# Four-deep buffering of the pair-output loads in the final combine, and finer start conditions for the first neighbour matmuls

A Trainium2 kernel in raw Bass, reviewed for correctness before it was run.

## The reference

~~~python
import numpy as np
import jax
import jax.numpy as jnp
def _softmax(x, axis=-1):
    return jax.nn.softmax(x, axis=axis)
def _gelu(x):
    return jax.nn.gelu(x, approximate=True)
def _silu(x):
    return jax.nn.silu(x)
def _sigmoid(x):
    return jax.nn.sigmoid(x)
def _layernorm(x, axis=-1, eps=1e-05):
    m = jnp.mean(x, axis=axis, keepdims=True)
    v = jnp.var(x, axis=axis, keepdims=True)
    return (x - m) / jnp.sqrt(v + eps)
def _scatter_add(tgt, idx, src, axis=0):
    return tgt.at[idx].add(src)
def _segment_sum(src, seg, n):
    return jax.ops.segment_sum(src, seg, n)
kernel_name = 'mk_adj_ffn_d1_adj_r2_445327'
def setup_inputs(seed: int=0):
    np.random.seed(seed)
    _w = jnp.asarray
    def _rec_inputs():
        import jax
        import jax.numpy as jnp
        _gk = jax.random.key(seed)
        x = -0.0002928 + 1 * jax.random.normal(jax.random.fold_in(_gk, 1), (4096, 256), jnp.float32)
        _a = jax.random.bernoulli(jax.random.fold_in(_gk, 2), 0.00390625, (4096, 4096))
        _a = jnp.logical_or(_a, jnp.swapaxes(_a, -1, -2))
        _a = jnp.logical_or(_a, jnp.eye(4096, dtype=bool))
        adj = _a.astype(jnp.int32)
        return (x, adj)
    x, adj = _rec_inputs()
    def _L0_gnn_setup():
        import jax, jax.numpy as jnp
        import numpy as np
        N, D_IN, D_OUT = (4096, 256, 256)
        key = jax.random.key(seed)
        ks = jax.random.split(key, 8)
        scale_in = 1.0 / np.sqrt(D_IN)
        scale_cat = 1.0 / np.sqrt(2 * D_OUT)
        return {'x': jax.random.normal(ks[0], (N, D_IN), dtype=jnp.float32), 'adj': jax.random.randint(ks[1], (N, N), 0, 2, dtype=jnp.int32), 'W_self': jax.random.uniform(ks[2], (D_IN, D_OUT), jnp.float32, -scale_in, scale_in), 'b_self': jax.random.uniform(ks[3], (D_OUT,), jnp.float32, -scale_in, scale_in), 'W_nb': jax.random.uniform(ks[4], (D_IN, D_OUT), jnp.float32, -scale_in, scale_in), 'b_nb': jax.random.uniform(ks[5], (D_OUT,), jnp.float32, -scale_in, scale_in), 'W_comb': jax.random.uniform(ks[6], (2 * D_OUT, D_OUT), jnp.float32, -scale_cat, scale_cat), 'b_comb': jax.random.uniform(ks[7], (D_OUT,), jnp.float32, -scale_cat, scale_cat)}
    _L0_gnn_all = _L0_gnn_setup()
    _L0_gnn_in = {k: v for k, v in _L0_gnn_all.items() if k in ('W_self', 'b_self', 'W_nb', 'b_nb', 'W_comb', 'b_comb')}
    del _L0_gnn_all
    def _L0_ffn_setup():
        import jax, jax.numpy as jnp
        import numpy as np
        B, T, D = (4, 1024, 256)
        E, H, K = (8, 256, 2)
        key = jax.random.key(seed)
        ks = jax.random.split(key, 8)
        s_in = 1.0 / np.sqrt(D)
        s_h = 1.0 / np.sqrt(H)
        return {'x': jax.random.normal(ks[0], (B, T, D), dtype=jnp.float32), 'Wg': jax.random.uniform(ks[1], (D, E), jnp.float32, -s_in, s_in), 'bg': jax.random.uniform(ks[2], (E,), jnp.float32, -s_in, s_in), 'W1': jax.random.uniform(ks[3], (E, D, H), jnp.float32, -s_in, s_in), 'b1': jax.random.uniform(ks[4], (E, H), jnp.float32, -s_in, s_in), 'W2': jax.random.uniform(ks[5], (E, H, H), jnp.float32, -s_h, s_h), 'b2': jax.random.uniform(ks[6], (E, H), jnp.float32, -s_h, s_h)}
    _L0_ffn_all = _L0_ffn_setup()
    _L0_ffn_in = {k: v for k, v in _L0_ffn_all.items() if k in ('Wg', 'bg', 'W1', 'b1', 'W2', 'b2')}
    del _L0_ffn_all
    return {'x': x, 'adj': adj, 'L0_gnn_W_self': _L0_gnn_in['W_self'], 'L0_gnn_b_self': _L0_gnn_in['b_self'], 'L0_gnn_W_nb': _L0_gnn_in['W_nb'], 'L0_gnn_b_nb': _L0_gnn_in['b_nb'], 'L0_gnn_W_comb': _L0_gnn_in['W_comb'], 'L0_gnn_b_comb': _L0_gnn_in['b_comb'], 'L0_ffn_Wg': _L0_ffn_in['Wg'], 'L0_ffn_bg': _L0_ffn_in['bg'], 'L0_ffn_W1': _L0_ffn_in['W1'], 'L0_ffn_b1': _L0_ffn_in['b1'], 'L0_ffn_W2': _L0_ffn_in['W2'], 'L0_ffn_b2': _L0_ffn_in['b2']}
def reference(x, adj, L0_gnn_W_self, L0_gnn_b_self, L0_gnn_W_nb, L0_gnn_b_nb, L0_gnn_W_comb, L0_gnn_b_comb, L0_ffn_Wg, L0_ffn_bg, L0_ffn_W1, L0_ffn_b1, L0_ffn_W2, L0_ffn_b2):
    import jax
    import jax.numpy as jnp
    def _L0_gnn_ref(x, adj, W_self, b_self, W_nb, b_nb, W_comb, b_comb):
        import jax, jax.numpy as jnp
        import numpy as np
        N, D_IN, D_OUT = (4096, 256, 256)
        mask = (adj > 0).astype(x.dtype)
        deg = jnp.sum(mask, axis=1, keepdims=True)
        agg = mask @ x / jnp.maximum(deg, 1.0)
        self_f = x @ W_self + b_self
        nb_f = agg @ W_nb + b_nb
        combined = jnp.concatenate([self_f, nb_f], axis=-1)
        out = combined @ W_comb + b_comb
        return jax.nn.relu(out)
    def _L0_ffn_ref(x, Wg, bg, W1, b1, W2, b2):
        import jax, jax.numpy as jnp
        import numpy as np
        B, T, D = (4, 1024, 256)
        E, H, K = (8, 256, 2)
        Bx, Tx, Dx = x.shape
        xf = x.reshape(-1, Dx)
        logits = xf @ Wg + bg
        topk_scores, topk_idx = jax.lax.top_k(logits, K)
        topk_w = jax.nn.softmax(topk_scores, axis=-1)
        h = jax.nn.gelu(jnp.einsum('nd,edh->neh', xf, W1) + b1, approximate=False)
        y = jnp.einsum('neh,ehf->nef', h, W2) + b2
        sel = jnp.take_along_axis(y, topk_idx[:, :, None], axis=1)
        out = jnp.sum(topk_w[:, :, None] * sel, axis=1)
        return out.reshape(Bx, Tx, -1)
    x = x + _L0_gnn_ref(_layernorm(x, axis=-1), adj, L0_gnn_W_self, L0_gnn_b_self, L0_gnn_W_nb, L0_gnn_b_nb, L0_gnn_W_comb, L0_gnn_b_comb)
    x = x + _L0_ffn_ref(_layernorm(x, axis=-1)[None], L0_ffn_Wg, L0_ffn_bg, L0_ffn_W1, L0_ffn_b1, L0_ffn_W2, L0_ffn_b2)[0]
    return x
_drawn_inputs = setup_inputs
def setup_inputs(seed=0):
    import zlib
    import numpy as np
    out = dict(_drawn_inputs(seed))
    spreads = {}
    factors = {'L0_gnn_b_self': 4.018, 'L0_gnn_b_nb': 3.623, 'L0_ffn_b1': 6.471}
    for name, (base, spread) in spreads.items():
        noise = np.random.default_rng([zlib.crc32(name.encode()), seed]).standard_normal(out[name].shape)
        drawn = base * np.exp(spread * noise) if base else spread * noise
        out[name] = jnp.asarray(drawn.astype(out[name].dtype))
    for name, factor in factors.items():
        out[name] = (out[name] * factor).astype(out[name].dtype)
    return out
~~~

## The kernel before

This version passed the check below.

Parts that the change does not touch are left out, as marked.

~~~python
from contextlib import ExitStack
import concourse.bass as bass
from concourse import mybir
ALU = mybir.AluOpType
ACT = mybir.ActivationFunctionType
AX = mybir.AxisListType
F32 = mybir.dt.float32
F16 = mybir.dt.float16
F8 = mybir.dt.float8e4
I32 = mybir.dt.int32
U32 = mybir.dt.uint32
RED = bass.bass_isa.ReduceOp
P = 128
Q = 32
G = P // Q
EPS = 1e-5
XS = 2.0 ** 11
def gnn_moe_kernel(nc, x, adj, W_self, b_self, W_nb, b_nb, W_comb, b_comb, Wg, bg, W1, b1, W2, b2, out):
    N, D = x.shape
    E, _, H = W1.shape
    NT = N // P
    B = 4
    NG = NT // B
    KT = D // P
    NQ = N // G
    TT = 2 * P
    CAP = N + TT
    ET = -(-((2 * N + E * (TT - 1)) // TT) // B) * B
    DUM = ET - 2 * N // TT
    RW = 2 * D + 4
    assert D == H == 2 * P and N % (G * P) == 0 and E == 8 and B == 4
    xs_dram = nc.dram_tensor("dispatched", (E * CAP + DUM * TT, RW), F16, kind="Internal").ap()
    yp_dram = nc.dram_tensor("pair_out", (2 * N, D), F32, kind="Internal").ap()
    x_v = x.rearrange("(g k c e) d -> g k c (e d)", g=G, k=NG, c=Q, e=B)
    out_v = out.rearrange("(g k c e) d -> g k c (e d)", g=G, k=NG, c=Q, e=B)
    adj_v = adj.rearrange("(b k r e) (g j) -> k e g r b j", b=G, k=NG, r=Q, e=B, g=G)
    yp_v = yp_dram[0:2 * N, :].rearrange("(g k c e) d -> g k c (e d)", g=G, k=NG, c=Q, e=2 * B)
    with ExitStack() as ctx:
        def sb(name, shape, dt):
            return ctx.enter_context(nc.sbuf_tensor(name, shape, dt))
        def sem(name):
            return ctx.enter_context(nc.semaphore(name))
        bank = [ctx.enter_context(nc.psum_tensor(f"bank{i}", [P, 512], F32)) for i in range(8)]
# ... lines 44 to 50 left out
        lbank, rbank, tbank = bank[4:6], bank[7], bank[6]
        x_sb = sb("x_sb", [P, NT, D], F32)
        rows = sb("rows", [P, NT * RW], F16)
        row16 = rows[:, :].rearrange("p (t d) -> p t d", t=NT)
# ... lines 55 to 57 left out
        z_hi = z_flat[:, :].rearrange("p (t d) -> p t d", t=NT)
        z_lo = sb("z_lo", [P, NT, D], F16)
        stage = sb("stage", [P, 4, 2, NQ], I32)
        mask = sb("mask", [P, 2, G, NQ], F8)
        maskT = sb("maskT", [P, 4, G * NQ], F8)
        w12 = sb("w12", [P, E, 2, 2, KT, H], F16)
        wst = sb("wst", [P, 2, KT, H], F32)
# ... lines 65 to 105 left out
        wden = sb("wden", [P, NT], F32)
        wts = sb("wts", [P, 2, NT], F32)
        fmx = sb("fmx", [P, 2], F32)
        fmr = sb("fmr", [P, 2], F32)
# ... lines 110 to 142 left out
            return setup_mem[:, cuts[0] - n:cuts[0]]
        wraw = cut_setup(4 * KT * D).rearrange("p (w t n) -> p w t n", w=4, t=KT)
        wT = cut_setup(2 * KT * D).rearrange("p (w t n) -> p w t n", w=2, t=KT)
        wsum = cut_setup(2 * KT * D).rearrange("p (t n) -> p t n", t=KT)
        bbig = cut_setup(2 * KT * P).rearrange("p (w t n) -> p w t n", w=2, t=KT)
        wf = cut_setup(2 * KT * D).bitcast(F16).rearrange("p (q t n) -> p q t n", q=2, t=KT)
        hl = cut_setup(4 * D).bitcast(F16).rearrange("p (a n) -> p a n", a=4)
        b2_bc = z_flat[:, :].bitcast(F32)[:, 0:E * H].rearrange("p (e n) -> p e n", e=E)
        ring = stage[:, :, :, :].rearrange("p a b c -> p (a b c)").bitcast(F32)
        def cut(n):
            cuts[1] += n
            assert cuts[1] <= 8 * NQ
            return ring[:, cuts[1] - n:cuts[1]]
        R = 4
        erow = cut(R * RW).bitcast(F16).rearrange("p (a s n) -> p a s n", a=R, s=2)
        erow32 = ring[:, 0:R * RW].bitcast(I32).rearrange("p (a s n) -> p a s n", a=R, s=2)
        ehid = cut(2 * TT * KT).rearrange("p (a t n) -> p a t n", a=2, t=KT)
        ehl = cut(2 * TT * KT).bitcast(F16).rearrange("p (a q t n) -> p a q t n", a=2, q=2, t=KT)
        exT = cut(2 * TT * KT).bitcast(F16).rearrange("p (a q n) -> p a (q n)", a=2, q=4)
        tge = cut(ET * E).rearrange("p (t e) -> p t e", t=ET)
        tgc = cut(ET * E).rearrange("p (t e) -> p t e", t=ET)
        cmpq = cut(E * N // TT).rearrange("p (e q) -> p e q", e=E)
        ysb = self_sb[:, 0:2 * R, 0:D].rearrange("p (a s) n -> p a s n", s=2)
        yin = z_lo[:, :, :].rearrange("p t n -> p (t n)").bitcast(F32).rearrange("p (a e k n) -> p a e k n", a=2, e=B, k=2)
        tp16 = [b_[:, 0:2 * P].bitcast(F16) for b_ in tps]
        etp16 = [b_[:, :].bitcast(F16) for b_ in tps]
        mask32 = [mask[:, i].rearrange("p b j -> p (b j)").bitcast(U32).rearrange("p (b k w) -> p b k w", b=G, k=NG) for i in range(2)]
        maskT32 = [maskT[:, i].bitcast(U32).rearrange("p (k b w) -> p b k w", b=G, k=NG) for i in range(4)]
        maskT8 = [maskT[:, i].rearrange("p (k m e) -> p k m e", k=NG, e=B) for i in range(4)]
        s_w, s_small, s_b12 = sem("weights_loaded"), sem("small_loaded"), sem("expert_biases_loaded")
        s_x = [sem("x0_loaded"), sem("x1_loaded"), sem("x2_loaded"), sem("x_rest_loaded")]
        s_iot, s_b2 = sem("table_iotas"), sem("b2_loaded")
        s_io, s_cst, s_idt, s_pad = sem("iotas"), sem("constants"), sem("identity"), sem("pad_rows")
        s_wtp, s_wtc, s_fold, s_wsum = sem("weights_transposed"), sem("wT_copied"), sem("weights_folded"), sem("fold_copied")
        s_fmx, s_fmr, s_fch, s_wf, s_bb, s_cp, s_cb = (sem(n) for n in (
            "fold_max", "fold_max_all", "fold_chain", "fold_split", "bias_spread", "const_product", "const_row"))
        s_st, s_ve, s_rs, s_nb = sem("stats_chain"), sem("variance"), sem("rstd"), sem("norm_scales")
        s_xh, s_hi, s_lo, s_tp, s_xT = sem("normalised"), sem("hi"), sem("lo"), sem("transposed"), sem("transposed_copied")
        s_zp, s_zhi, s_zlo = sem("setup_product"), sem("z_hi_made"), sem("z_lo_made")
        s_adj = [sem(f"adj_loaded{i}") for i in range(4)]
        s_mD, s_mA, s_T, s_mm = sem("mask_by_vector"), sem("mask_by_scalar"), sem("mask_transposed"), sem("neighbours_summed")
        s_dg, s_ts, s_x1, s_s2, s_ve2, s_rs2, s_rx2 = (sem(n) for n in (
            "degree_chain", "acc_read", "x1_made", "stats2_chain", "variance2", "rstd2", "scale2"))
        s_xh2, s_hi2, s_lo2, s_tp2, s_xT2, s_lgp = (sem(n) for n in (
            "normalised2", "hi2", "lo2", "transposed2", "transposed2_copied", "logits_product"))
        s_lg = sem("logits")
        s_rc, s_both, s_sl, s_rkp, s_slot = (sem(n) for n in ("route_chain", "one_hots", "slot_chain", "ranks", "slots"))
        s_sc = sem("dispatched")
        s_ew, s_emx, s_emr, s_ech, s_es, s_eh, s_el = (sem(n) for n in (
            "expert_weights_loaded", "expert_max", "expert_max_all", "expert_chain", "expert_scales",
            "expert_hi", "expert_lo"))
        s_tot, s_tch, s_tab, s_padw, s_dum = (sem(n) for n in (
            "totals", "table_chain", "tables", "pads_written", "dummies_written"))
        s_wd, s_wx, s_wc, s_wm = sem("logit_gap"), sem("gap_exp"), sem("mix_chain"), sem("mix_weights")
        s_er = [sem(f"expert_rows_loaded{i}") for i in range(R)]
        s_etp, s_idc, s_exT, s_ehp, s_eg, s_ehi, s_elo, s_eyp, s_ey = (sem(n) for n in (
            "e_transposed", "e_numbers_copied", "e_transposed_copied", "e_hidden_product", "e_hidden", "e_hidden_hi", "e_hidden_lo",
            "e_out_product", "e_out"))
        s_ysc = [sem(f"outputs_scattered{i}") for i in range(R)]
        s_yl, s_o1, s_o2, s_out = [sem("pairs_loaded0"), sem("pairs_loaded1")], sem("first_added"), sem("second_added"), sem("out_written")
        class Chain:
            def __init__(self, eng, s, base):
                self.eng, self.s, self.base, self.n = eng, s, base, 0
            def __call__(self, ins):
                self.n += 1
                ins.then_inc(self.s, 1)
                self.eng.wait_ge(self.s, self.base + self.n)
        def flat(a, t):
            return a[:, at(t), :].rearrange("p o n -> p (o n)")
        def spread(a, n=B):
            return a[:, :].rearrange("p (o e) -> p o e", o=1).to_broadcast((P, n, E))
        def at(t, n=1):
            return slice(t, t + n) if isinstance(t, int) else bass.ds(t, n)
        def div(t, u, known, lag, n):
            return (known - lag) // n if known is not None else (B // n) * kreg[0] + (u - lag) // n
        kreg = [None]
        X1, NORM, LOGIT, SCORE, HOT, SLOT = 3, 4, 5,7,10,12
        PT, PL, PR = 3,4,9
        EMAX, ESCALE, ESPLIT = 1, 2, 3
        GATE_STEPS = NT + SLOT - B + 1
        def steps(eng, step, peel, end, total=None, tail=0):
            total = NT if total is None else total
            for t in range(B * peel):
                step(t, t, t)
            with eng.Fori(peel, total // B - tail) as k:
                kreg[0] = k
                for e in range(B):
# ... lines 230 to 256 left out
        def _(sp):
            def load_x(k, s):
                for g in range(G):
                    sp.dma_start(x_sb[Q * g:Q * g + Q, B * k:B * k + B, :].rearrange("p e d -> p (e d)"),
                                 x_v[g, k]).then_inc(s, 16)
            for k in range(NG):
                load_x(k, s_x[min(k, 3)])
            def load_adj(t, u, known):
                for h in range(2):
                    s = 2 * (u % 2) + h
                    if known is None or known >= 2:
                        sp.wait_ge((s_mD, s_mA)[h], t - 1)
                    for g in range(G):
                        if known is not None:
                            src = adj_v[t // B, t % B, g]
                        else:
                            src = adj_v[bass.ds(kreg[0], 1), u, g].rearrange("o r b j -> (o r) b j")
                        sp.dma_start(stage[Q * g:Q * g + Q, s], src[:, 2 * h:2 * h + 2, :]).then_inc(s_adj[s], 16)
            steps(sp, load_adj, 1, NT)
            sp.wait_ge(s_mm, NT)
            sp.dma_start(b2_bc[:, :, :].rearrange("p e n -> p (e n)"),
                         b2.rearrange("(o e) n -> o (e n)", o=1).to_broadcast((P, E * H))).then_inc(s_b2, 16)
            write_pads(sp, range(0, E, 2))
            sp.wait_ge(s_padw, 16 * E)
            sp.wait_ge(s_dum, 16 * DUM)
            sp.wait_ge(s_sc, 16 * 2 * NT)
            def load_rows(t, u, known):
                a = u % R
                if known is None or known >= R:
                    sp.wait_ge(s_etp, t - R + 1)
                    sp.wait_ge(s_idc, t - R + 1)
                    apart(sp)
                row = sp.value_load(tab[0:1, 0, at(t)], min_val=0, max_val=E * CAP + (DUM - 1) * TT)
                sp.dma_start(erow[:, a], xs_dram[bass.ds(row, TT), :].rearrange("(p s) n -> p s n", s=2)).then_inc(s_er[a], 16)
            steps(sp, load_rows, 1, ET, ET)
            for a in range(R):
                sp.wait_ge(s_ysc[a], 32 * (ET // R))
            def load_pairs(k, par, first):
                if not first:
                    sp.wait_ge(s_o2, B * (k - 1))
                    apart(sp)
                for g in range(G):
                    src = yp_v[g, k] if first else yp_v[g, at(k)].rearrange("o c n -> (o c) n")
                    sp.dma_start(yin[Q * g:Q * g + Q, par].rearrange("p e k n -> p (e k n)"), src).then_inc(s_yl[par], 16)
            for k in range(2):
                load_pairs(k, k, True)
            with sp.Fori(1, NG // 2) as kk:
                for par in range(2):
                    load_pairs(2 * kk + par, par, False)
            sp.wait_ge(s_out, 16 * G * NG)
        @block.gpsimd
        def _(pool):
            gp = nc.gpsimd
            gp.iota(diff[:, :], [[1, P]], base=0, channel_multiplier=-1).then_inc(s_io, 1)
            gp.memset(mhalf[:, :], -0.5).then_inc(s_io, 1)
            small = dict(channel_multiplier=0, allow_small_or_imprecise_dtypes=True)
            gp.iota(iota8[:, :], [[1, E]], base=0, **small).then_inc(s_io, 1)
            gp.iota(region[:, :], [[CAP, E]], base=0, **small).then_inc(s_io, 1)
            gp.iota(q256[:, :], [[TT, N // TT]], base=0, **small).then_inc(s_iot, 1)
            gp.iota(tio[:, :], [[1, ET]], base=0, **small).then_inc(s_iot, 1)
            for g in range(G):
                pool.wait_ge(s_io, 4 + g)
                gp.iota(row32[Q * g:Q * g + Q, :, D:D + 1], [[2 * P, NG], [2, B], [0, 1]], base=2 * NQ * g,
                        channel_multiplier=2 * B).then_inc(s_io, 1)
            pool.wait_ge(s_io, 8)
            gp.memset(pad[:, :, :], 0.0).then_inc(s_pad, 1)
            pool.wait_ge(s_pad, 1)
            gp.iota(pad32[:, :, D:D + 1], [[1, 2], [0, 1]], base=2 * N, channel_multiplier=2).then_inc(s_pad, 1)
            def rstd(k):
                pool.wait_ge(s_ve, k + 1)
                gp.tensor_tensor(rs[:, 0, at(B * k, B)], ve[:, 0, at(B * k, B)], mhalf[:, :], ALU.pow).then_inc(s_rs, 1)
            rstd(0)
# ... lines 329 to 374 left out
            def scatter(t, u, known):
# ... lines 376 to 379 left out
                for s in range(2):
                    gp.indirect_dma_start(
                        out=yp_dram[:, :], out_offset=bass.IndirectOffsetOnAxis(ap=enum[:, a, s:s + 1], axis=0),
                        in_=ysb[:, a, s, :], in_offset=None, bounds_check=2 * N - 1, oob_is_err=False).then_inc(s_ysc[a], 16)
            steps(pool, scatter, 1, ET, ET)
        @block.scalar
        def _(act):
# ... lines 387 to 396 left out
            def setup_step(t, u, known):
                if live(known, 0):
                    if known is None or known >= 2:
                        act.wait_ge(s_lo, t - 1)
                    act.wait_ge(s_nb, div(t, u, known, 0, B) + 1)
                    sc.activation(xh[:, u % 2, :], flat(x_sb, t), ACT.Identity, bias=nbx[:, at(t)],
                                  scale=rs[:, 0, at(t)]).then_inc(s_xh, 1)
                    if known is None or known >= 4:
# ... lines 405 to 415 left out
            AHEAD = (NT - 2, NT)
            def masks(t, u, known):
# ... lines 418 to 422 left out
                sc.activation(mask[:, u % 2, 2:4, :], stage[:, s], ACT.Sigmoid, bias=m100[:, 0:1], scale=200.0,
                              saturate=False).then_inc(s_mA, 1)
            act.wait_ge(s_cst, 1)
            steps(act, setup_step, 2, NT + 4, tail=2)
# ... lines 427 to 464 left out
            steps(act, expert_step, 1, ET, ET)
            with act.Fori(0, NG) as k:
                act.wait_ge(s_o2, B * k + B)
                for g in range(G):
                    act.dma_start(out_v[g, bass.ds(k, 1)].rearrange("o c n -> (o c) n"),
                                  x_sb[Q * g:Q * g + Q, bass.ds(B * k, B), :].rearrange("p e d -> p (e d)")).then_inc(s_out, 16)
        @block.vector
        def _(dve):
            v = nc.vector
            def stats_a(k):
                for e in range(B):
                    v.bn_stats(st6[:, 0, e, :], flat(x_sb, B * k + e)).then_inc(s_st, 1)
                dve.wait_ge(s_st, 2 * B * k + B)
                for e in range(B):
# ... lines 479 to 482 left out
                v.tensor_scalar(ve[:, 0, at(B * k, B)], mv[:, :, 1],
                                EPS, XS ** -2, ALU.add, ALU.mult).then_inc(s_ve, 1)
            def stats_b(k):
                dve.wait_ge(s_rs, k + 1)
# ... lines 487 to 518 left out
            dve.wait_ge(s_cp, 1)
            v.tensor_tensor(const_bc[:, :], cbank[:, 0:D], bc_bc[:, :], ALU.add).then_inc(s_cb, 1)
            dve.wait_ge(s_x[1], 16 * G)
            stats_a(1)
# ... lines 523 to 532 left out
            def setup_step(t, u, known):
                nxt = div(t, u, known, 0, B) + 2
                if u % B == 0 and (known is None or known + 2 * B < NT):
                    if known == 0:
                        dve.wait_ge(s_x[2], 16 * G)
                    else:
                        dve.wait_ge(s_x[3], 16 * G * (NG - 3))
                    stats_a(nxt)
                if live(known, 5):
# ... lines 542 to 545 left out
                    v.scalar_tensor_tensor(self_sb[:, at(t - 5), 0:D].rearrange("p o d -> p (o d)"), b_[:, 0:D],
                                           scw[:, 2:3], const_bc[:, :], ALU.mult, ALU.add)
                    dve.wait_ge(s_zhi, t - 4)
                    v.scalar_tensor_tensor(flat(z_lo, t - 5), b_[:, D:2 * D], 2.0 ** -19,
                                           z_hi[:, at(t - 5), 0:D].rearrange("p o d -> p (o d)"),
                                           ALU.mult, ALU.subtract).then_inc(s_zlo, 1)
                if u % B == 2 and (known is None or known + 2 * B - 2 < NT):
                    stats_b(nxt)
# ... lines 554 to 559 left out
            AHEAD, AHEAD_T = (NT - 2, NT), (NT + 1, NT + 3)
            def masks(t, u, known):
# ... lines 562 to 565 left out
                apart(dve)
                v.tensor_scalar(mask[:, u % 2, 0:2, :], stage[:, s], 0.0, None, ALU.is_gt, saturate=False).then_inc(s_mD, 1)
            def mask_transpose(t, u, known):
                dve.wait_ge(s_mD, t + 1)
# ... lines 570 to 576 left out
            def main_step(t, u, known):
                if live(known, NORM):
                    j = t - NORM
                    dve.wait_ge(s_rs2, j + 1)
                    if known is None or known - NORM >= 2:
                        dve.wait_ge(s_hi2, j - 1)
                    v.tensor_scalar(xh[:, (u - NORM) % 2, :], flat(x_sb, j), mv2[:, (u - NORM) % 4, 0:1], rs[:, 1, at(j)],
                                    ALU.subtract, ALU.mult).then_inc(s_xh2, 1)
                if live(known, X1):
# ... lines 586 to 590 left out
                if live(known, X1):
# ... lines 592 to 594 left out
                    v.scalar_tensor_tensor(tsum[:, r % 2, :], p[:, 0:D], rdeg[:, r:r + 1],
                                           self_sb[:, at(j), 0:D].rearrange("p o d -> p (o d)"), ALU.mult, ALU.add).then_inc(s_ts, 1)
                if live(known, NORM):
                    i = t - NORM
# ... lines 599 to 601 left out
                if live(known, X1):
                    dve.wait_ge(s_ts, j + 1)
                    v.scalar_tensor_tensor(flat(x_sb, j), tsum[:, r % 2, :], 0.0, flat(x_sb, j), ALU.max, ALU.add).then_inc(s_x1, 1)
                if live(known, 0) and known not in (0, 1):
                    mask_transpose(t, u, known)
                if live(known, X1):
                    dve.wait_ge(s_x1, j + 1)
                    apart(dve)
                    v.bn_stats(st6[:, 1, r, :], flat(x_sb, j)).then_inc(s_s2, 1)
                    dve.wait_ge(s_s2, 2 * j + 1)
                    apart(dve)
                    v.bn_aggr(mv2[:, r, :], st6[:, 1, r, :]).then_inc(s_s2, 1)
                    dve.wait_ge(s_s2, 2 * j + 2)
                    v.tensor_scalar(ve[:, 1, at(j)], mv2[:, r, 1:2], EPS, XS ** -2, ALU.add, ALU.mult).then_inc(s_ve2, 1)
                if u % B == EMAX % B and live(known, EMAX):
                    expert_max(div(t, u, known, EMAX, B))
# ... lines 618 to 621 left out
                if live(known, SCORE):
                    i = t - SCORE
                    dve.wait_ge(s_lgp, i + 1)
                    v.scalar_tensor_tensor(lg[:, (u - SCORE) % B, :], lbank[(u - SCORE) % 2][:, 0:E], scw[:, 3:4], bg_bc[:, :],
                                           ALU.mult, ALU.add).then_inc(s_lg, 1)
                if u % B == HOT % B and live(known, HOT):
                    choose(div(t, u, known, HOT, B))
                if u % B == SLOT % B and live(known, SLOT):
                    slots(div(t, u, known, SLOT, B))
            def expert_max(k):
                dve.wait_ge(s_ew, 32 * (k + 1))
                dve.wait_ge(s_b12, 16)
                for w in range(2):
                    v.tensor_reduce(emx[:, w:w + 1], wst[:, w].rearrange("p t n -> p (t n)"), AX.X, ALU.max, apply_absolute_value=True)
                v.tensor_reduce(emx[:, 2:3], flat(b1c, k), AX.X, ALU.max, apply_absolute_value=True).then_inc(s_emx, 1)
            def expert_scales(k):
                dve.wait_ge(s_emr, k + 1)
                ch = Chain(dve, s_ech, 4 * k)
                v.tensor_copy(ecl[:, 0:2], emr[:, 0:2])
                ch(v.scalar_tensor_tensor(ecl[:, 2:3], emr[:, 0:1], float(D), emr[:, 2:3], ALU.mult, ALU.add))
                powers(ch, ep2[:, :], ein[:, :], ecl[:, :])
                v.tensor_scalar(sc1[:, at(k)], ep2[:, 0:1], 2.0 ** -14 / XS, None, ALU.mult)
# ... lines 644 to 653 left out
            def choose(k):
# ... lines 655 to 670 left out
                ch(last)
                ch(v.tensor_tensor(both[:, :, :], hot[:, 0], hot[:, 1], ALU.add))
                ch(v.tensor_copy(base[:, 0, :], base[:, B, :]))
                for b_ in range(B - 1):
                    ch(v.tensor_tensor(base[:, b_ + 1, :], base[:, b_, :], both[:, b_, :], ALU.add))
                v.tensor_tensor(base[:, B, :], base[:, B - 1, :], both[:, B - 1, :], ALU.add).then_inc(s_both, 1)
                assert ch.n == HN
            HN = 6 + B - 1
            def slots(k):
                dve.wait_ge(s_rkp, k + 1)
                ch = Chain(dve, s_sl, 3 * k)
                ch(v.tensor_tensor(rk[:, :, :], rbank[:, 0:B * E].rearrange("p (b e) -> p b e", b=B), spread(region), ALU.add))
                for c in range(2):
                    last = v.tensor_tensor(pick[:, c], hot[:, c], rk[:, :, :], ALU.mult)
                ch(last)
                ch(v.tensor_reduce(slotf[:, :, :], pick[:, :, :, :], AX.X, ALU.add))
                v.tensor_copy(slot[:, at(B * k, B), :].rearrange("p t c -> p c t"), slotf[:, :, :]).then_inc(s_slot, 1)
            steps(dve, main_step, 4, GATE_STEPS + 1)
# ... lines 689 to 692 left out
            ch(v.tensor_tensor(cmpq[:, :, :], cntt[:, :].rearrange("p (e o) -> p e o", o=1).to_broadcast((P, E, N // TT)),
                               q256[:, :].rearrange("p (o q) -> p o q", o=1).to_broadcast((P, E, N // TT)), ALU.is_gt))
            ch(v.tensor_reduce(nti[:, :], cmpq[:, :, :], AX.X, ALU.add))
            ch(v.tensor_tensor_scan(cinc[:, :], onesE[:, :], nti[:, :], 0.0, ALU.mult, ALU.add))
            ch(v.tensor_scalar(coef[:, :], nti[:, :], -float(TT), float(CAP), ALU.mult, ALU.add))
            ch(v.tensor_tensor(tge[:, :, :], tio[:, :].rearrange("p (t o) -> p t o", o=1).to_broadcast((P, ET, E)), spread(cinc, ET), ALU.is_ge))
            ch(v.tensor_tensor(tgc[:, :, :], tge[:, :, :], spread(coef, ET), ALU.mult))
            ch(v.tensor_reduce(tjmp[:, :], tgc[:, :, :], AX.X, ALU.add))
            ch(v.tensor_reduce(texp[:, :], tge[:, :, :], AX.X, ALU.add))
            v.scalar_tensor_tensor(tab[:, 0, :], tio[:, :], float(TT), tjmp[:, :], ALU.mult, ALU.add)
            v.tensor_scalar(tab[:, 1, :], texp[:, :], float(E - 1), None, ALU.min).then_inc(s_tab, 1)
            v.tensor_tensor(padrow[:, :], cntt[:, :], region[:, :], ALU.add).then_inc(s_tab, 1)
            v.tensor_tensor(wdif[:, :], m12[:, :, 1], m12[:, :, 0], ALU.subtract).then_inc(s_wd, 1)
            dve.wait_ge(s_wx, 1)
            ch(v.tensor_scalar(wden[:, :], wexp[:, :], 1.0, None, ALU.add))
            ch(v.reciprocal(wts[:, 0, :], wden[:, :]))
            v.tensor_tensor(wts[:, 1, :], wexp[:, :], wts[:, 0, :], ALU.mult).then_inc(s_wm, 1)
            expert_of = {}
            def expert_step(t, u, known):
# ... lines 712 to 717 left out
                if live(known, 3, ET):
                    j, a, ex = t - 3, (u - 3) % R, expert_of[3]
                    dve.wait_ge(s_eyp, j + 1)
                    if known is None or known - 3 >= R:
                        dve.wait_ge(s_ysc[a], 32 * div(t, u, known, 3, R))
                    v.scalar_tensor_tensor(ysb[:, a, :, :], fold[(u - 3) % 2][:, :].rearrange("p (s n) -> p s n", s=2),
                                           sc2[:, bass.ds(ex, 1)], b2_bc[:, bass.ds(ex, 1), :].to_broadcast((P, 2, H)),
                                           ALU.mult, ALU.add).then_inc(s_ey, 1)
                if live(known, 1, ET):
                    j, r, ex = t - 1, (u - 1) % 2, expert_of[1]
                    dve.wait_ge(s_ehi, j + 1)
                    v.scalar_tensor_tensor(ehl[:, r, 1].rearrange("p t n -> p (t n)"), ehid[:, r].rearrange("p t n -> p (t n)"),
                                           shs[:, bass.ds(ex, 1)], ehl[:, r, 0].rearrange("p t n -> p (t n)"),
                                           ALU.mult, ALU.subtract).then_inc(s_elo, 1)
                    a = (u - 1) % R
                    if known is None or known - 1 >= R:
                        dve.wait_ge(s_ysc[a], 32 * div(t, u, known, 1, R))
                    v.scalar_tensor_tensor(enum[:, a, :], erow32[:, a, :, D + 1], texp[:, at(j)], erow32[:, a, :, D],
                                           ALU.not_equal, ALU.add).then_inc(s_idc, 1)
            dve.wait_ge(s_b2, 16)
            steps(dve, expert_step, 2, ET + 3, ET)
            def combine(k, kk, par):
                dve.wait_ge(s_yl[par], 16 * G * (kk + 1))
                for e in range(B):
                    t = B * k + e
                    v.scalar_tensor_tensor(flat(x_sb, t), yin[:, par, e, 0, :], wts[:, 0, at(t)], flat(x_sb, t), ALU.mult, ALU.add).then_inc(s_o1, 1)
                for e in range(B):
                    t = B * k + e
                    dve.wait_ge(s_o1, B * (k + 1))
                    v.scalar_tensor_tensor(flat(x_sb, t), yin[:, par, e, 1, :], wts[:, 1, at(t)], flat(x_sb, t), ALU.mult, ALU.add).then_inc(s_o2, 1)
            dve.wait_ge(s_wm, 1)
            with dve.Fori(0, NG // 2) as kk:
                for par in range(2):
                    combine(2 * kk + par, kk, par)
        @block.tensor
        def _(pe):
            mm = nc.tensor.matmul
            PARTS = ((0, 0), (1, 0), (0, 1))
            pe.wait_ge(s_idt, 1)
            pe.wait_ge(s_w, 48)
            for w in range(2):
                for kt in range(KT):
                    for dt in range(KT):
                        last = nc.tensor.transpose(wps[w][:, kt * D + dt * P:kt * D + dt * P + P],
                                                   wraw[:, w, dt, kt * P:kt * P + P], identf[:, :])
                last.then_inc(s_wtp, 1)
            pe.wait_ge(s_wtc, 2)
            for dt in range(KT):
                for w in range(2):
                    for kt in range(KT):
                        last = mm(fold[dt][:, w * D:w * D + D], wT[:, w, kt, dt * P:dt * P + P], wraw[:, 2 + w, kt, :],
                                  start=(kt == 0), stop=(kt == KT - 1))
            last.then_inc(s_fold, 1)
            pe.wait_ge(s_bb, 2 * KT)
            for w in range(2):
                for kt in range(KT):
                    last = mm(cbank[:, 0:D], bbig[:, w, kt, :], wraw[:, 2 + w, kt, :],
                              start=(w + kt == 0), stop=(w + kt == KT))
            last.then_inc(s_cp, 1)
            def setup_step(t, u, known):
# ... lines 778 to 785 left out
                if live(known, 3):
                    if known == 3:
                        pe.wait_ge(s_wf, 2)
                        pe.wait_ge(s_wsum, KT)
                    pe.wait_ge(s_xT, t - 2)
                    if known is None or known >= 7:
                        pe.wait_ge(s_zlo, t - 6)
                    n = 0
                    for xp, wp in PARTS:
                        for kt in range(KT):
                            last = mm(zbank[(u - 3) % 4][:, :], xT[:, (u - 3) % 4, (xp * KT + kt) * P:(xp * KT + kt + 1) * P],
                                      wf[:, wp, kt, :], start=(n == 0), stop=(n == 3 * KT - 1))
                            n += 1
                    last.then_inc(s_zp, 1)
            pe.wait_ge(s_idt, 2)
            steps(pe, setup_step, 2, NT + 3)
            def neighbours(u, half):
                n = NT // 2
                for i in range(n * half, n * half + n):
                    a = maskT8[u % 4][:, i // B, :, i % B]
                    mm(acc[u % 2][:, 0:D + 1], a, z_hi[:, i, :], start=(i == 0), stop=False)
                    last = mm(acc[u % 2][:, 0:D], a, z_lo[:, i, :], start=False, stop=(i == NT - 1))
                return last
            def main_step(t, u, known):
                if live(known, 0):
                    pe.wait_ge(s_T, t + 1)
                    if known is None or known >= 2:
                        pe.wait_ge(s_ts, t - 1)
                    apart(pe)
                    neighbours(u, 0)
                if live(known, PT):
                    j = t - PT
                    pe.wait_ge(s_lo2, j + 1)
                    if known is None or known - PT >= 2:
                        pe.wait_ge(s_xT2, j - 1)
                    for q in range(2 * KT):
                        last = mm(tps[(u - PT) % 2][:, q * P:q * P + P],
                                  row16[:, at(j), q * P:q * P + P].rearrange("p o d -> p (o d)"), ident[:, :],
                                  start=True, stop=True)
                    last.then_inc(s_tp2, 1)
                if live(known, 0):
                    neighbours(u, 1).then_inc(s_mm, 1)
                if live(known, PL):
                    j = t - PL
                    pe.wait_ge(s_xT2, j + 1)
                    if known is None or known - PL >= 2:
                        pe.wait_ge(s_lg, j - 1)
                    n = 0
                    for xp, wp in PARTS:
                        for kt in range(KT):
                            last = mm(lbank[(u - PL) % 2][:, 0:E], xT[:, (u - PL) % 4, (xp * KT + kt) * P:(xp * KT + kt + 1) * P],
                                      wg_s[:, wp, kt, :], start=(n == 0), stop=(n == 3 * KT - 1))
                            n += 1
                    last.then_inc(s_lgp, 1)
                if u % B == PR % B and live(known, PR):
                    k = div(t, u, known, PR, B)
                    pe.wait_ge(s_both, k + 1)
                    mm(rbank[:, 0:B * E], upper[:, :], both[:, :, :].rearrange("p b e -> p (b e)"), start=True, stop=False)
                    mm(rbank[:, 0:B * E], ones[:, :], base[:, 0:B, :].rearrange("p b e -> p (b e)"), start=False, stop=True).then_inc(s_rkp, 1)
            pe.wait_ge(s_zlo, NT)
            pe.wait_ge(s_zlo, NT)
            pe.wait_ge(s_xT, NT)
            pe.wait_ge(s_cst, 4)
            pe.wait_ge(s_wf, 4)
            pe.wait_ge(s_cb, 1)
            steps(pe, main_step, 3, NT + PR - B + 1)
            mm(tbank[:, 0:E], ones[:, :], base[:, B, :], start=True, stop=True).then_inc(s_tot, 1)
            expert_of = {}
            def expert_step(t, u, known):
                load_experts(pe, expert_of, (1, 2), t, u, known)
                if live(known, 0, ET):
                    a = u % R
                    pe.wait_ge(s_er[a], 16 * (div(t, u, known, 0, R) + 1))
                    if known is None or known >= 2:
                        pe.wait_ge(s_exT, t - 1)
                    for q in range(2 * KT):
                        for s in range(2):
                            last = nc.tensor.transpose(etp16[u % 2][:, q * TT + s * P:q * TT + s * P + P],
                                                       erow[:, a, s, q * P:q * P + P], ident[:, :])
                    last.then_inc(s_etp, 1)
                if live(known, 1, ET):
                    j, r = t - 1, (u - 1) % 2
                    pe.wait_ge(s_exT, j + 1)
                    if known is None or known - 1 >= 2:
# ... lines 870 to 898 left out
_INS = ['x', 'adj', 'L0_gnn_W_self', 'L0_gnn_b_self', 'L0_gnn_W_nb', 'L0_gnn_b_nb', 'L0_gnn_W_comb', 'L0_gnn_b_comb',
        'L0_ffn_Wg', 'L0_ffn_bg', 'L0_ffn_W1', 'L0_ffn_b1', 'L0_ffn_W2', 'L0_ffn_b2']
def kernel(**inputs):
    import numpy as _np
    import concourse.bacc as _bacc
    from concourse import mybir as _mybir
    from concourse.bass_utils import run_bass_kernel_spmd as _run
    nc = _bacc.Bacc("TRN2", target_bir_lowering=False, num_devices=1)
    arrays, args = {}, []
    for name in _INS:
        a = _np.ascontiguousarray(inputs[name])
        arrays[f"in_{name}_dram"] = a
        args.append(nc.dram_tensor(f"in_{name}_dram", a.shape, _mybir.dt.from_np(a.dtype), kind="ExternalInput").ap())
    args.append(nc.dram_tensor("out_0_dram", inputs['x'].shape, _mybir.dt.float32, kind="ExternalOutput").ap())
# ... lines 913 to 916 left out
~~~

## The change

The final combine loads expert outputs from `yp_dram` through four SBUF buffers instead of two. The two new buffers reuse `maskT`, whose adjacency masks are no longer needed by then, so more loads can be in flight ahead of the Vector engine. The Tensor engine also no longer waits for all of `z_lo` before its main loop. It starts the first half of row tile 0 once the bank it accumulates in is free and the first 16 tiles of z exist, and it waits for the remaining tiles only before the second half.

~~~diff
--- before.py
+++ after.py
@@ -162,9 +162,11 @@
         tge = cut(ET * E).rearrange("p (t e) -> p t e", t=ET)
         tgc = cut(ET * E).rearrange("p (t e) -> p t e", t=ET)
         cmpq = cut(E * N // TT).rearrange("p (e q) -> p e q", e=E)
         ysb = self_sb[:, 0:2 * R, 0:D].rearrange("p (a s) n -> p a s n", s=2)
-        yin = z_lo[:, :, :].rearrange("p t n -> p (t n)").bitcast(F32).rearrange("p (a e k n) -> p a e k n", a=2, e=B, k=2)
+        yin = [m.bitcast(F32).rearrange("p (a e k n) -> p a e k n", a=2, e=B, k=2)[:, a] for m in
+               (z_lo[:, :, :].rearrange("p t n -> p (t n)"), maskT[:, :, :].rearrange("p a n -> p (a n)")) for a in range(2)]
+        Y = len(yin)
         tp16 = [b_[:, 0:2 * P].bitcast(F16) for b_ in tps]
         etp16 = [b_[:, :].bitcast(F16) for b_ in tps]
         mask32 = [mask[:, i].rearrange("p b j -> p (b j)").bitcast(U32).rearrange("p (b k w) -> p b k w", b=G, k=NG) for i in range(2)]
         maskT32 = [maskT[:, i].bitcast(U32).rearrange("p (k b w) -> p b k w", b=G, k=NG) for i in range(4)]
@@ -198,9 +200,9 @@
         s_etp, s_idc, s_exT, s_ehp, s_eg, s_ehi, s_elo, s_eyp, s_ey = (sem(n) for n in (
             "e_transposed", "e_numbers_copied", "e_transposed_copied", "e_hidden_product", "e_hidden", "e_hidden_hi", "e_hidden_lo",
             "e_out_product", "e_out"))
         s_ysc = [sem(f"outputs_scattered{i}") for i in range(R)]
-        s_yl, s_o1, s_o2, s_out = [sem("pairs_loaded0"), sem("pairs_loaded1")], sem("first_added"), sem("second_added"), sem("out_written")
+        s_yl, s_o1, s_o2, s_out = [sem(f"pairs_loaded{i}") for i in range(Y)], sem("first_added"), sem("second_added"), sem("out_written")
         class Chain:
             def __init__(self, eng, s, base):
                 self.eng, self.s, self.base, self.n = eng, s, base, 0
             def __call__(self, ins):
@@ -292,18 +294,18 @@
             for a in range(R):
                 sp.wait_ge(s_ysc[a], 32 * (ET // R))
             def load_pairs(k, par, first):
                 if not first:
-                    sp.wait_ge(s_o2, B * (k - 1))
+                    sp.wait_ge(s_o2, B * (k - Y + 1))
                     apart(sp)
                 for g in range(G):
                     src = yp_v[g, k] if first else yp_v[g, at(k)].rearrange("o c n -> (o c) n")
-                    sp.dma_start(yin[Q * g:Q * g + Q, par].rearrange("p e k n -> p (e k n)"), src).then_inc(s_yl[par], 16)
-            for k in range(2):
+                    sp.dma_start(yin[par][Q * g:Q * g + Q].rearrange("p e k n -> p (e k n)"), src).then_inc(s_yl[par], 16)
+            for k in range(Y):
                 load_pairs(k, k, True)
-            with sp.Fori(1, NG // 2) as kk:
-                for par in range(2):
-                    load_pairs(2 * kk + par, par, False)
+            with sp.Fori(1, NG // Y) as kk:
+                for par in range(Y):
+                    load_pairs(Y * kk + par, par, False)
             sp.wait_ge(s_out, 16 * G * NG)
         @block.gpsimd
         def _(pool):
             gp = nc.gpsimd
@@ -739,17 +741,17 @@
             def combine(k, kk, par):
                 dve.wait_ge(s_yl[par], 16 * G * (kk + 1))
                 for e in range(B):
                     t = B * k + e
-                    v.scalar_tensor_tensor(flat(x_sb, t), yin[:, par, e, 0, :], wts[:, 0, at(t)], flat(x_sb, t), ALU.mult, ALU.add).then_inc(s_o1, 1)
+                    v.scalar_tensor_tensor(flat(x_sb, t), yin[par][:, e, 0, :], wts[:, 0, at(t)], flat(x_sb, t), ALU.mult, ALU.add).then_inc(s_o1, 1)
                 for e in range(B):
                     t = B * k + e
                     dve.wait_ge(s_o1, B * (k + 1))
-                    v.scalar_tensor_tensor(flat(x_sb, t), yin[:, par, e, 1, :], wts[:, 1, at(t)], flat(x_sb, t), ALU.mult, ALU.add).then_inc(s_o2, 1)
+                    v.scalar_tensor_tensor(flat(x_sb, t), yin[par][:, e, 1, :], wts[:, 1, at(t)], flat(x_sb, t), ALU.mult, ALU.add).then_inc(s_o2, 1)
             dve.wait_ge(s_wm, 1)
-            with dve.Fori(0, NG // 2) as kk:
-                for par in range(2):
-                    combine(2 * kk + par, kk, par)
+            with dve.Fori(0, NG // Y) as kk:
+                for par in range(Y):
+                    combine(Y * kk + par, kk, par)
         @block.tensor
         def _(pe):
             mm = nc.tensor.matmul
             PARTS = ((0, 0), (1, 0), (0, 1))
@@ -807,8 +809,10 @@
                     last = mm(acc[u % 2][:, 0:D], a, z_lo[:, i, :], start=False, stop=(i == NT - 1))
                 return last
             def main_step(t, u, known):
                 if live(known, 0):
+                    if known == 0:
+                        pe.wait_ge(s_zlo, NT - 3)
                     pe.wait_ge(s_T, t + 1)
                     if known is None or known >= 2:
                         pe.wait_ge(s_ts, t - 1)
                     apart(pe)
@@ -823,8 +827,10 @@
                                   row16[:, at(j), q * P:q * P + P].rearrange("p o d -> p (o d)"), ident[:, :],
                                   start=True, stop=True)
                     last.then_inc(s_tp2, 1)
                 if live(known, 0):
+                    if known == 0:
+                        pe.wait_ge(s_zlo, NT)
                     neighbours(u, 1).then_inc(s_mm, 1)
                 if live(known, PL):
                     j = t - PL
                     pe.wait_ge(s_xT2, j + 1)
@@ -841,10 +847,8 @@
                     k = div(t, u, known, PR, B)
                     pe.wait_ge(s_both, k + 1)
                     mm(rbank[:, 0:B * E], upper[:, :], both[:, :, :].rearrange("p b e -> p (b e)"), start=True, stop=False)
                     mm(rbank[:, 0:B * E], ones[:, :], base[:, 0:B, :].rearrange("p b e -> p (b e)"), start=False, stop=True).then_inc(s_rkp, 1)
-            pe.wait_ge(s_zlo, NT)
-            pe.wait_ge(s_zlo, NT)
             pe.wait_ge(s_xT, NT)
             pe.wait_ge(s_cst, 4)
             pe.wait_ge(s_wf, 4)
             pe.wait_ge(s_cb, 1)
~~~

## The check

The check is the build for the chip, then a run in the instruction-level simulator with its race detector on. The run must end, and the outputs must be finite and agree with the reference within bounds. The ways it can end:

A. it passes
B. a data race: two accesses to the same memory (SBUF, PSUM or DRAM) that nothing orders, a PSUM bank conflict among them
C. a semaphore race: a wait that different increments can meet, or an increment or clear that is not ordered with a wait and can change what the wait sees
D. deadlock or hang: instructions wait on each other for ever, whether the build finds the cycle, the simulator stops, or the run times out
E. NaN or inf turns up in an output or on the way
F. wrong values: finite, but they differ from the reference by more than the check allows
G. a read of memory that was never written or still holds another tile's data, or an access out of bounds
H. the build refuses the kernel: no space, an operand or instruction that the hardware rules do not allow, or a check of the builder such as low-precision accumulation
I. the chip stops the program with an error

## The review, before the run

**First neighbour product against the tail of setup (least trusted).** Both `pe.wait_ge(s_zlo, NT)` lines are gone from before the loop. Step 0 now waits `s_zlo >= NT - 3`, which is 29, and then 32 before `neighbours(u, 1)`.

- Inputs: half 0 reads z tiles 0..15 and half 1 reads 16..31. The Vector engine raises `s_zlo` once per tile, in order, after `dve.wait_ge(s_zhi, t - 4)`. So 29 proves `z_hi` and `z_lo` for tiles 0..28, and 32 proves all of them.
- PSUM: the definitions of `acc` and `zbank` are in left-out lines, and they may share banks. Setup tile j uses `zbank[j % 4]`, so tiles 28, 29, 30 and 31 are the last users of slots 0, 1, 2 and 3.
- A wait of 29 frees exactly `zbank[0]`. If only inputs mattered, 16 would be enough, and PE already holds 28 from its last setup step (`t - 6` with t = 34). The number 29 therefore fits `acc[0]` being `zbank[0]`.
- `acc[1]` is first written in step 1, after the wait for 32. If `acc` is disjoint from `zbank`, the wait is merely stricter than needed.
- Only `acc[0]` lying on `zbank[1..3]` would collide. The Trainium skill's PSUM page says that accesses by two engines to different banks are safe, so late reads of slots 1..3 beside writes to slot 0 are fine.
- The last read of tile 28's bank is the instruction that raises `s_zlo`. The setup loop already relies on the same signal to reuse `zbank` (`pe.wait_ge(s_zlo, t - 6)`).

**Trip selection.** `known == 0` holds only on the first peeled call, because `steps` passes `step(t, t, t)` for t in 0..11 and the hardware loop follows. Steps 1 and later inherit the wait for 32 by program order.

**Deadlock.** `s_T >= 1` and `s_zlo >= 32` come from the Vector setup loop, which of PE's work consumes only setup work. Before the change, PE main started after that loop's last z product, so nothing there depends on PE main. The waits on `s_xT`, `s_cst`, `s_wf` and `s_cb` remain before the loop.

**`maskT` as a load buffer.** The Vector engine writes it through `maskT32` and PE reads it through `maskT8`. PE waits `s_T >= t + 1` and raises `s_mm` on the last matmul of each tile. SP has already passed `sp.wait_ge(s_mm, NT)`, and later the `s_ysc` waits. Every mask write and read is therefore ordered before the loads. No visible expert-phase code touches `maskT`; the ring buffers lie in `stage`.

**Shapes.** `maskT` holds 4·4096 fp8 bytes, which is 4096 fp32 per partition. `z_lo` holds 32·256 fp16, also 4096 fp32. Each splits into 2·4·2·256 exactly. Each load moves 32 partitions by 2048 fp32, matching `yp_v[g, k]`, and four loads fill all 128 partitions, so nothing unwritten is read. `maskT` is already viewed as 32-bit words, so alignment is fine.

**Load and combine counts.** Y = 4 and NG = 8. The first loads fill k = 0..3, and `Fori(1, 2)` runs one trip for k = 4..7.

- Reload k waits `s_o2 >= 4(k - 3)`: 4 for k = 4 and 16 for k = 7. That is the completion of combine k - 4, the last user of that buffer.
- Each `s_o2` instruction follows `s_o1 >= 4(k + 1)`, so the reads of the first expert's rows are finished too.
- `s_yl[par]` reaches 64 and then 128; the waits are 64·(kk + 1) for kk = 0 and 1. Reloads start only after the previous wait on that semaphore was met, so completions from two rounds cannot mix. This matches the Trainium skill's DMA page, which asks for one semaphore per in-flight slot.
- `combine` covers k = 0..7 and t = 0..31 once each, so the output waits `B * k + B` still hold.

**Build.** Partial indexing of these views existed before. A one-trip loop leaves `k` usable by `at(k)` whether it is an integer or a register. There are two more semaphores, about 104 in total.

**Numerics.** The accumulation order and the formulas are unchanged.

Chances: A 83%, B 8%, C 2%, D 1%, E 0.5%, F 1.5%, G 1%, H 2.5%, I 0.5%.

Forecast: A.

## The result

The version passed the check.

## Which parts matter

Each of these was run through the same check:

- the change without its part at lines 202 to 296 (from `s_yl, s_o1, s_o2, s_out = [sem("pairs_loaded0"), sem("pairs_loaded1")]`) of the kernel before: was refused by the build ("IndexError: list index out of range /   line 917, in kernel: gnn_moe_kernel(nc, *args) /   line 258, in gnn_moe_kernel: @block.sync")

## Why

**Early start of tile 0 on PE.** Two waits for `NT` before the loop became `pe.wait_ge(s_zlo, NT - 3)` before the first half and `pe.wait_ge(s_zlo, NT)` before the second, both under `known == 0`. With NT = 32 these are 29 and 32.

- Inputs: the first half reads z tiles 0 to 15, the second 16 to 31. The Vector instruction that raises `s_zlo` follows `dve.wait_ge(s_zhi, t - 4)`, so each count covers both `z_hi` and `z_lo` of its tile.
- Banks: PE leaves its setup loop having waited for 28 (`t - 6` at t = 34). The 29th increment marks the end of the Vector reads of tile 28's product, which sat in `zbank[0]`. Tiles 29 to 31 may still be in `zbank[1]` to `zbank[3]` while `acc[0]` is written.
- `acc[1]` is first written in step 1, after the wait for 32 in PE program order.

The definitions of `acc` and `zbank` are left out. The pass shows that the waits together order whatever sharing exists, but not which bank is shared. If `acc[0]` is `zbank[0]`, a wait of 28 on `s_zlo` would not by itself order PE's first write after the reads of tile 28's product. The wait `s_T >= 1` that follows might, but the Vector lines that raise `s_T` are left out (not run).

**No cycle there.** In code order PE waits at the head of its main loop, after all its setup products. Vector raises `s_zlo` in its setup loop, before its main loop. The last z products it needs are earlier in PE's stream.

**`maskT` as load buffer.** PE reads `maskT8` and raises `s_mm` once per row tile, on the last matmul of the second half. SP passes `sp.wait_ge(s_mm, NT)` long before `load_pairs`, so mask writes, which precede those reads, and the reads themselves are finished. The same wait covers `z_lo`. Each memory holds 4096 fp32 per partition, which is exactly 2·4·2·256.

**Reloading the four buffers.** NG = 8 and Y = 4. The first loads fill k = 0 to 3. `Fori(1, NG // Y)` makes one trip, for k = 4 to 7. `sp.wait_ge(s_o2, B * (k - Y + 1))` gives 4, 8, 12 and 16, the completion of combines 0 to 3, each the last user of the buffer reloaded.

- Writing `B * (k - Y)` would give 0 for k = 4 and let the load overwrite buffer 0 during combine 0 (not run).
- The old `B * (k - 1)` would give 12 for k = 4. That is only later than needed (not run).

**Counts on `s_yl`.** Each load adds 4·16 = 64, and combine waits for 64 and then 128. A reload follows the combine that waited on the earlier 64, so two rounds never mix on one semaphore.

**The run with a part left out.** With lines 202 to 296 as before, the build stopped with "IndexError: list index out of range". `s_yl` then had two entries while `for k in range(Y):` indexes four. The list of semaphores must grow with the buffers. Because that build stopped, it says nothing about the wait on `s_o2`, which was restored with it. No run isolates the wait of 29, the wait of 32 or the choice of `maskT`.

## On a chip

The Trainium skill's PSUM page says that two engines in one bank and quadrant at once raise `PSUM_COLLISION` and can return wrong data, so the new overlap of PE writes with late Vector reads stays safe on a chip only if PE's first write to each shared bank is ordered after those reads. The simulator pass supports that, but no chip run is shown. Whether the deeper buffers or the earlier start save any time is shown by nothing here.

## The review in hindsight

The forecast of A was right. The deciding step was working out what 29 means: PE already holds 28, so the extra increment frees exactly `zbank[0]`, and inputs alone would have needed only 16. That made the odd constant look like a bank release, with the second wait of 32 covering the rest before `acc[1]` is touched.

The reload arithmetic, 4 for k = 4 and 16 for k = 7, settled the other half of the change, together with `sp.wait_ge(s_mm, NT)` for `maskT`. The review marked this part as least trusted and said that the bank map is in left-out lines; its largest chance after a pass was 8% on a data race. No real flaw stands out in the steps.

## What to carry to other kernels

When a buffer count grows, recompute together the semaphore list, the first loads, the loop bounds and the reuse wait; here a semaphore list left at two made the build fail. For each reload, put numbers into the wait and check that it names the last user of that slot. When a blanket wait is split into smaller ones, ask of each smaller count which inputs it proves ready and which PSUM bank it proves drained.
